# A change to a kernel

A Trainium2 kernel in Tile for eight cores. Each change is traced through the code before it is run; then its result is given, and at the end why.

## The inputs

From the reference program:

~~~python
kernel_name = 'mk_seq_postln_d1_jaxref_r8_63142f'
~~~

The reference program's inputs, by name, type and shape, before any split over the cores:

~~~text
L0_attn_x: bfloat16 [16, 512, 128]
L0_attn_Wq: bfloat16 [128, 128]
L0_attn_bq: bfloat16 [128]
L0_attn_Wk: bfloat16 [128, 128]
L0_attn_bk: bfloat16 [128]
L0_attn_Wv: bfloat16 [128, 128]
L0_attn_bv: bfloat16 [128]
L0_attn_Wo: bfloat16 [128, 128]
L0_attn_bo: bfloat16 [128]
L0_ffn_Wg: bfloat16 [128, 8]
L0_ffn_We: bfloat16 [8, 128, 128]
L0_ffn_be: bfloat16 [8, 128]
~~~

## The kernel

This version passes the check below. Lines that stand in the diff are not repeated here, as marked.

~~~python
# ... lines 1 to 5 stand in the diff
F32 = mybir.dt.float32
# ... lines 7 to 12 stand in the diff
def _consts():
    c = {}
    I = np.eye(128, dtype=np.float32)
# ... lines 16 to 38 stand in the diff
    nc = tc.nc
# ... lines 40 to 296 stand in the diff
~~~

## The check

Each version is built for the chip and then run in the instruction-level simulator with its race detector on. The run must end, and the outputs must be finite and agree with the reference within bounds. A version can fail by a data race, a semaphore race, a deadlock, NaN or inf, wrong values, a read of memory that it has not written, or a refusal by the build. The simulator fills memory that was never written with NaN and refuses most reads of bytes that still belong to an earlier tile. Tile gives a tile its slot at its first write; tiles of one tag take their slots in the order in which the code first writes them, while other ready work may be reordered; a deadlock over slots is found when the kernel is built.

## Change 1, to the kernel above

~~~diff
--- before.py
+++ after.py
@@ -1,5 +1,6 @@
 import numpy as np
 import ml_dtypes
+from contextlib import ExitStack
 import concourse.bass as bass
 from concourse import mybir
 BF = mybir.dt.bfloat16
@@ -7,6 +8,7 @@
 AF = mybir.ActivationFunctionType
 OP = mybir.AluOpType
 AX = mybir.AxisListType
+ET = mybir.EngineType
 bf16 = ml_dtypes.bfloat16
 def input_shard_spec():
     return {"L0_attn_x": (("core_a", "core_b", "hbm"), None, None)}
@@ -16,23 +18,26 @@
     R = np.zeros((128, 128), np.float32)
     for h in range(16):
         for d in range(8):
-            o2 = h * 8 + d
             if d < 4:
-                R[h * 8 + d + 4, o2] = -1.0
+                R[h * 8 + d + 4, h * 8 + d] = -1.0
             else:
-                R[h * 8 + d - 4, o2] = 1.0
+                R[h * 8 + d - 4, h * 8 + d] = 1.0
     C = I - 1.0 / 128
-    c["mats"] = np.concatenate([I, R, C, np.full((128, 1), 1 / 128, np.float32)], 1).astype(bf16)
+    row0 = np.zeros((128, 128), np.float32)
+    row0[0] = 1.0
+    c["mats"] = np.concatenate([I, R], 1).astype(bf16)
+    c["mats2"] = np.concatenate([C, np.zeros((128, 8)), np.full((128, 1), 1 / 128, np.float32), row0], 1).astype(bf16)
     theta = 1250.0 ** (-2.0 * np.arange(4) / 8)
     pos = np.arange(1, 513)
     ang = theta[:, None].astype(np.float32) * pos[None, :].astype(np.float32)
     cos = np.tile(np.cos(ang), (32, 1))
     sin = np.tile(np.sin(ang), (32, 1))
     s = 1 / np.sqrt(8.0)
-    c["cs"] = np.stack([cos * s, sin * s, cos, sin], 1).astype(bf16)
-    km = np.zeros((128, 4), np.float32)
+    cs = np.stack([cos * s, sin * s, cos, sin], 1).astype(bf16)
+    c["cs"] = np.stack([cs[:, :, :256], cs[:, :, 256:]], 0)
+    km = np.zeros((128, 16), np.float32)
     for p in range(128):
-        km[p, (p // 8) % 4] = 1
+        km[p, p // 8] = 1
     c["km"] = km
     return c
 def kernel(tc, ins, outs):
@@ -40,257 +45,374 @@
     K = _consts()
     x, out = ins["L0_attn_x"], outs[0]
     d_mats = nc.inline_tensor(K["mats"], name="c_mats")
+    d_mats2 = nc.inline_tensor(K["mats2"], name="c_mats2")
     d_cs = nc.inline_tensor(K["cs"], name="c_cs")
     d_km = nc.inline_tensor(K["km"], name="c_km")
-    from contextlib import ExitStack
+    W = {k: ins["L0_attn_" + k] for k in ("Wq", "Wk", "Wv", "Wo", "bq", "bk", "bv", "bo")}
     with ExitStack() as es:
         cp = es.enter_context(tc.sbuf_pool(name="const", bufs=1))
         wk = es.enter_context(tc.sbuf_pool(name="work", bufs=2))
         sm = es.enter_context(tc.sbuf_pool(name="small", bufs=2))
-        pp = es.enter_context(tc.sbuf_pool(name="ptiles", bufs=3))
+        pp = es.enter_context(tc.sbuf_pool(name="ptiles", bufs=12))
         ps_s = es.enter_context(tc.psum_pool(name="ps_s", bufs=2))
         ps_o = es.enter_context(tc.psum_pool(name="ps_o", bufs=1))
-        ps_m = es.enter_context(tc.psum_pool(name="ps_m", bufs=2))
-        mats = cp.tile([128, 385], BF, name="mats")
-        ident, rotm, cen = mats[:, 0:128], mats[:, 128:256], mats[:, 256:384]
-        xs = cp.tile([128, 2, 4, 128], BF, name="xs")
-        wq = cp.tile([128, 128], BF, name="wq")
-        wkk = cp.tile([128, 128], BF, name="wkk")
-        wv = cp.tile([128, 128], BF, name="wv")
-        wo = cp.tile([128, 128], BF, name="wo")
-        cs = cp.tile([128, 4, 512], BF, name="cs")
-        km = cp.tile([128, 4], F32, name="km")
+        ps_m = es.enter_context(tc.psum_pool(name="ps_m", bufs=3))
+        mats = cp.tile([128, 256], BF, name="mats")
+        ident, rotm = mats[:, 0:128], mats[:, 128:256]
+        M = cp.tile([128, 265], BF, name="M")
+        cen, row0 = M[:, 0:128], M[:, 137:265]
+        xs = [cp.tile([128, 2, 128], BF, name=f"xs{u}") for u in range(4)]
+        w_sb = {k: cp.tile([128, 128], BF, name="w" + k) for k in ("Wq", "Wk", "Wv", "Wo")}
+        cs = [cp.tile([128, 4, 256], BF, name=f"cs{i}") for i in range(2)]
+        km = cp.tile([128, 16], F32, name="km")
         we = cp.tile([128, 8, 128], BF, name="we")
-        M = cp.tile([128, 138], BF, name="M")
+        bcol = {k: cp.tile([128, 1], BF, name="c" + k) for k in ("bq", "bk", "bv", "bo")}
+        beS = cp.tile([128, 2, 128], BF, name="beS")
+        def ldx(eng, u):
+            eng.dma_start(out=xs[u][:], in_=x[u // 2, (u % 2) * 256:(u % 2) * 256 + 256].rearrange("(t p) d -> p t d", p=128))
+        def ldb(eng, k):
+            eng.dma_start(out=bcol[k][:], in_=W[k].rearrange("(p o) -> p o", o=1))
         nc.sync.dma_start(out=mats[:], in_=d_mats[:, :])
-        nc.scalar.dma_start(out=wq[:], in_=ins["L0_attn_Wq"][:, :])
-        nc.sync.dma_start(out=xs[:, 0], in_=x[0].rearrange("(p i) d -> p i d", i=4))
-        nc.scalar.dma_start(out=wkk[:], in_=ins["L0_attn_Wk"][:, :])
-        nc.sync.dma_start(out=cs[:], in_=d_cs[:, :, :])
-        nc.scalar.dma_start(out=wv[:], in_=ins["L0_attn_Wv"][:, :])
+        nc.scalar.dma_start(out=w_sb["Wq"][:], in_=W["Wq"][:, :])
+        ldx(nc.sync, 0)
+        nc.scalar.dma_start(out=w_sb["Wk"][:], in_=W["Wk"][:, :])
+        ldb(nc.sync, "bq")
+        ldb(nc.scalar, "bk")
+        nc.scalar.preload_act_table_set("natural_log_exp_and_others")
+        nc.sync.dma_start(out=cs[0][:], in_=d_cs[0])
         nc.sync.dma_start(out=km[:], in_=d_km[:, :])
-        bcol = cp.tile([128, 4], BF, name="bcol")
-        for n, k in enumerate(["bq", "bk", "bv", "bo"]):
-            nc.gpsimd.dma_start(out=bcol[:, n:n + 1], in_=ins["L0_attn_" + k].rearrange("(p o) -> p o", o=1))
-        nc.sync.dma_start(out=xs[:, 1], in_=x[1].rearrange("(p i) d -> p i d", i=4))
-        nc.scalar.dma_start(out=wo[:], in_=ins["L0_attn_Wo"][:, :])
-        nc.gpsimd.dma_start(out=M[:, 128:136], in_=ins["L0_ffn_Wg"][:, :])
+        nc.sync.dma_start(out=w_sb["Wv"][:], in_=W["Wv"][:, :])
+        ldx(nc.sync, 1)
+        nc.sync.dma_start(out=cs[1][:], in_=d_cs[1])
+        ldx(nc.sync, 2)
+        ldx(nc.sync, 3)
+        nc.sync.dma_start(out=M[:], in_=d_mats2[:, :])
+        nc.sync.dma_start(out=M[:, 128:136], in_=ins["L0_ffn_Wg"][:, :])
+        nc.sync.dma_start(out=w_sb["Wo"][:], in_=W["Wo"][:, :])
+        ldb(nc.sync, "bv")
+        ldb(nc.sync, "bo")
+        va = [cp.tile([128, 2, 16, 9], BF, name=f"va{u}") for u in range(4)]
+        kM = [cp.tile([128, 16, 256], BF, name=f"kM{u}") for u in range(4)]
+        for u in range(4):
+            nc.gpsimd.memset(va[u][:], 1.0)
+        for u in (1, 2, 3):
+            nc.gpsimd.memzero(kM[u][:])
         nc.gpsimd.dma_start(out=we[:], in_=ins["L0_ffn_We"].rearrange("e d h -> d e h"))
-        beS = cp.tile([32, 4, 128], BF, name="beS")
-        nc.vector.memset(beS[:], 0.0)
-        for i in range(4):
+        nc.gpsimd.memzero(beS[:])
+        for i in range(2):
             nc.gpsimd.dma_start(out=beS[8 * i:8 * i + 8, i, :], in_=ins["L0_ffn_be"][:, :])
-        ones = cp.tile([1, 512], BF, name="ones")
-        nc.vector.memset(ones[:], 1.0)
-        epsc = cp.tile([128, 1], F32, name="epsc")
-        nc.vector.memset(epsc[:], 1e-5)
-        def evac(o, i):
-            nc.vector.tensor_copy(out=o, in_=i)
+        epsc = cp.tile([128, 2], F32, name="epsc")
+        nc.vector.memset(epsc[:, 0:1], 1e-5)
+        nc.vector.memset(epsc[:, 1:2], 1e-10)
+        onesm = cp.tile([128, 128], BF, name="onesm")
+        nc.vector.memset(onesm[:], 1.0)
+        dpad = [cp.tile([128, 128], BF, name=f"dpad{i}") for i in range(2)]
+        for t in dpad:
+            nc.gpsimd.memzero(t[:])
+        brow = cp.tile([128, 138], BF, name="brow")
+        nc.gpsimd.memzero(brow[:])
         wqT = cp.tile([128, 256], BF, name="wqT")
         wkT = cp.tile([128, 256], BF, name="wkT")
         wvT = cp.tile([128, 128], BF, name="wvT")
         woM = cp.tile([128, 138], BF, name="woM")
-        for src, dst, rhs, n in ((wq, wqT, mats[:, 0:256], 256), (wkk, wkT, mats[:, 0:256], 256),
-                                 (wv, wvT, mats[:, 0:128], 128)):
-            p = ps_m.tile([128, 512], F32, name="m")
-            nc.tensor.matmul(p[:, :n], src[:], rhs, start=True, stop=True)
-            evac(dst[:], p[:, :n])
-        nc.vector.tensor_copy(out=M[:, 0:128], in_=cen)
-        nc.vector.tensor_copy(out=M[:, 136:137], in_=mats[:, 384:385])
-        p = ps_m.tile([128, 512], F32, name="m")
-        nc.tensor.matmul(p[:, :137], wo[:], M[:, :137], start=True, stop=True)
-        evac(woM[:, :137], p[:, :137])
         brot = cp.tile([128, 2], F32, name="brot")
-        p = ps_m.tile([128, 512], F32, name="m")
-        nc.tensor.matmul(p[:, :2], rotm, bcol[:, 0:2], start=True, stop=True)
-        evac(brot[:], p[:, :2])
-        bcf = cp.tile([128, 2], F32, name="bcf")
-        evac(bcf[:], bcol[:, 0:2])
-        brow = cp.tile([1, 138], BF, name="brow")
-        p = ps_m.tile([128, 512], F32, name="m")
-        nc.tensor.matmul(p[:1, :137], bcol[:, 3:4], M[:, :137], start=True, stop=False)
-        nc.tensor.matmul(p[:1, :137], bcol[:, 2:3], woM[:, :137], start=False, stop=True)
-        evac(brow[:, :137], p[:1, :137])
-        onesm = cp.tile([128, 128], BF, name="onesm")
-        nc.vector.memset(onesm[:], 1.0)
+        bres = cp.tile([128, 1], F32, name="bres")
         csg = cp.tile([128, 8], F32, name="csg")
-        p = ps_m.tile([128, 512], F32, name="m")
-        nc.tensor.matmul(p[:, :8], onesm[:], M[:, 128:136], start=True, stop=True)
-        evac(csg[:], p[:, :8])
-        xT = cp.tile([128, 2, 512], BF, name="xT")
-        qT = cp.tile([128, 2, 512], BF, name="qT")
-        kM = cp.tile([128, 2, 4, 512], BF, name="kM")
-        va = cp.tile([128, 2, 4, 16, 9], BF, name="va")
-        nc.gpsimd.memset(va[:], 1.0)
-        oT = cp.tile([128, 2, 512], BF, name="oT")
-        res = cp.tile([128, 2, 4, 128], BF, name="res")
-        def project(b):
-            p = ps_m.tile([128, 4, 128], BF, name="mt", tag="m")
-            for i in range(4):
-                nc.tensor.transpose(p[:, i], xs[:, b, i], ident)
-            evac(xT[:, b].rearrange("d (p i) -> d i p", i=4), p[:])
-            for src, bi, ci in ((wqT, 0, 0), (wkT, 1, 2)):
-                t = wk.tile([128, 2, 512], BF, name="ropet")
+        xT = [cp.tile([128, 256], BF, name=f"xT{u}") for u in range(4)]
+        qT = [cp.tile([128, 256], BF, name=f"qT{u}") for u in range(4)]
+        oT = [cp.tile([128, 256], BF, name=f"oT{u}") for u in range(4)]
+        res = [cp.tile([128, 2, 128], BF, name=f"res{u}") for u in range(4)]
+        every = [cp.tile([128, 8, 256], BF, name=f"every{u}") for u in range(4)]
+        def mt(shape, dt=F32, nm="m"):
+            return ps_m.tile(shape, dt, name=nm, tag="m")
+        def wprep(k, dst, n, act):
+            p = mt([128, 512])
+            nc.tensor.matmul(p[:, :n], w_sb[k][:], mats[:, :n], start=True, stop=True)
+            if act:
+                nc.scalar.copy(dst[:], p[:, :n])
+            else:
+                nc.vector.tensor_copy(out=dst[:], in_=p[:, :n])
+        def prep_late():
+            p = mt([128, 512])
+            nc.tensor.matmul(p[:, :137], w_sb["Wo"][:], M[:, :137], start=True, stop=True)
+            nc.tensor.matmul(p[:, 256:264], onesm[:], M[:, 128:136], start=True, stop=True)
+            nc.vector.tensor_copy(out=woM[:, :137], in_=p[:, :137])
+            nc.vector.tensor_copy(out=csg[:], in_=p[:, 256:264])
+            yield
+            yield
+            p = mt([128, 512])
+            nc.tensor.matmul(p[:1, :137], bcol["bo"][:], M[:, :137], start=True, stop=False)
+            nc.tensor.matmul(p[:1, :137], bcol["bv"][:], woM[:, :137], start=False, stop=True)
+            nc.vector.tensor_copy(out=brow[:1, :137], in_=p[:1, :137])
+            p = mt([128, 512])
+            nc.tensor.matmul(p[:, :1], cen, bcol["bo"][:], start=True, stop=False)
+            nc.tensor.matmul(p[:, :1], woM[:, 0:128], bcol["bv"][:], start=False, stop=True)
+            nc.vector.tensor_copy(out=bres[:], in_=p[:, :1])
+            yield
+        def proj(u, first=False):
+            half = u % 2
+            p = mt([128, 2, 128], BF, "mt")
+            for i in range(2):
+                nc.tensor.transpose(p[:, i], xs[u][:, i], ident)
+            nc.vector.tensor_copy(out=xT[u][:], in_=p[:].rearrange("a b c -> a (b c)"))
+            if not first:
+                yield
+            for src, bk, bi, ci in ((wqT, "bq", 0, 0), (wkT, "bk", 1, 2)):
+                p = mt([128, 2, 256])
                 for r in range(2):
-                    p = ps_m.tile([128, 512], F32, name="m")
-                    nc.tensor.matmul(p[:], src[:, r * 128:(r + 1) * 128], xT[:, b], start=True, stop=True)
-                    bias = (bcf if r == 0 else brot)[:, bi:bi + 1]
-                    nc.vector.scalar_tensor_tensor(t[:, r], p[:], bias, cs[:, ci + r], op0=OP.add, op1=OP.mult)
+                    nc.tensor.matmul(p[:, r], src[:, r * 128:(r + 1) * 128], xT[u][:], start=True, stop=True)
+                t = wk.tile([128, 2, 256], BF, name="ropet")
+                for r in range(2):
+                    bias = bcol[bk][:] if r == 0 else brot[:, bi:bi + 1]
+                    nc.vector.scalar_tensor_tensor(t[:, r], p[:, r], bias, cs[half][:, ci + r], op0=OP.add, op1=OP.mult)
                 if bi == 0:
-                    nc.vector.tensor_add(qT[:, b], t[:, 0], t[:, 1])
+                    nc.vector.tensor_add(qT[u][:], t[:, 0], t[:, 1])
                 else:
-                    kk = wk.tile([128, 512], BF, name="kk")
+                    kk = wk.tile([128, 256], BF, name="kk")
                     nc.vector.tensor_add(kk[:], t[:, 0], t[:, 1])
-                    for j in range(4):
-                        nc.vector.tensor_scalar(kM[:, b, j], kk[:], km[:, j:j + 1], None, op0=OP.mult)
-            p = ps_m.tile([128, 4, 128], F32, name="m4", tag="m")
-            for kb in range(4):
-                nc.tensor.matmul(p[:, kb], xT[:, b, kb * 128:(kb + 1) * 128], wvT[:], start=True, stop=True)
-            evac(va[:, b, :, :, 0:8], p[:].rearrange("p k (h d) -> p k h d", d=8))
-        def attention(b):
-            po = ps_o.tile([128, 4, 256], F32, name="po")
-            for gp in (0, 2):
-                for jp in (0, 2):
-                    pt = pp.tile([128, 5, 2, 512], BF, name="pt")
-                    for s in range(5):
-                        sc = ps_s.tile([128, 2, 512], F32, name="sc")
-                        for gi in range(2):
-                            g = gp + gi
-                            rows = slice(32 * g, 32 * g + 32)
-                            if s < 2:
-                                parts = [(jp + s, 0, 0)]
-                            elif s < 4:
-                                parts = [(jp + s - 2, 1, 0), (jp + s - 2, 3, 384)]
+                    if u == 0:
+                        for h in range(16):
+                            if h % 4 == 3:
+                                nc.scalar.activation(kM[u][:, h], kk[:], AF.Copy, scale=km[:, h:h + 1])
                             else:
-                                parts = [(jp, 2, 0), (jp + 1, 2, 256)]
-                            for j, kb, c0 in parts:
-                                n = 512 - 128 * kb
-                                nc.tensor.matmul(sc[:, gi, c0:c0 + n], kM[rows, b, j, kb * 128:(kb + 1) * 128],
-                                                 qT[rows, b, kb * 128:], start=True, stop=True)
-                        nc.scalar.activation(pt[:, s], sc[:], AF.Exp)
-                        if s < 2:
-                            v = pt[:, s, :, 0:128]
-                            pat = [[0, 2], [1, 128]]
-                        else:
-                            st = 384 if s < 4 else 256
-                            v = pt[:, s].rearrange("p g (c x) -> p g c x", x=128)[:, :, 0:(st // 128) + 1:st // 128, :]
-                            pat = [[0, 2], [0, 2], [1, 128]]
-                        nc.gpsimd.affine_select(out=v, in_=v, pattern=pat, compare_op=OP.is_ge, fill=0.0,
-                                                base=0, channel_multiplier=-1)
-                    for gi in range(2):
-                        for jj in range(2):
-                            h = 4 * (gp + gi) + jp + jj
-                            for qt in range(4):
-                                for kb in range(qt + 1):
-                                    if kb == 0:
-                                        blk = pt[:, jj, gi, qt * 128:(qt + 1) * 128]
-                                    elif kb == 1:
-                                        blk = pt[:, 2 + jj, gi, (qt - 1) * 128:qt * 128]
-                                    elif kb == 2:
-                                        blk = pt[:, 4, gi, jj * 256 + (qt - 2) * 128:jj * 256 + (qt - 1) * 128]
-                                    else:
-                                        blk = pt[:, 2 + jj, gi, 384:512]
-                                    nc.tensor.matmul(po[:, qt, h * 9:h * 9 + 9], blk, va[:, b, kb, h, :],
-                                                     start=(kb == 0), stop=(kb == qt))
-            pov = po[:, :, 0:144].rearrange("p t (h d) -> p t h d", d=9)
-            rs = sm.tile([128, 4, 16], F32, name="rs")
-            nc.vector.reciprocal(rs[:], pov[:, :, :, 8])
-            on = wk.tile([128, 4, 16, 8], BF, name="on")
-            nc.vector.tensor_tensor(on[:], pov[:, :, :, 0:8], rs[:].unsqueeze(3).to_broadcast([128, 4, 16, 8]), op=OP.mult)
-            p = ps_m.tile([128, 4, 128], BF, name="mt", tag="m")
-            for qt in range(4):
-                nc.tensor.transpose(p[:, qt], on[:, qt].rearrange("p h d -> p (h d)"), ident)
-            evac(oT[:, b], p[:].rearrange("p a c -> p (a c)"))
-        def ffn(b):
-            p = ps_m.tile([128, 512], F32, name="m")
-            nc.tensor.matmul(p[:], brow[:, 0:128], ones[:], start=True, stop=False)
-            nc.tensor.matmul(p[:], cen, xT[:, b], start=False, stop=False)
-            nc.tensor.matmul(p[:], woM[:, 0:128], oT[:, b], start=False, stop=True)
-            rcT = wk.tile([128, 512], BF, name="rcT")
-            evac(rcT[:], p[:])
-            rcTv = rcT[:].rearrange("d (p i) -> d i p", i=4)
-            xTv = xT[:, b].rearrange("d (p i) -> d i p", i=4)
-            oTv = oT[:, b].rearrange("d (p i) -> d i p", i=4)
-            rc = wk.tile([128, 4, 137], F32, name="rc")
-            for i2 in range(2):
-                p = ps_m.tile([128, 2, 256], F32, name="m2", tag="m")
-                for ii in range(2):
-                    i = i2 * 2 + ii
-                    nc.tensor.matmul(p[:, ii, :137], ones[:, 0:128], brow[:, :137], start=True, stop=False)
-                    nc.tensor.matmul(p[:, ii, :137], xTv[:, i], M[:, :137], start=False, stop=False)
-                    nc.tensor.matmul(p[:, ii, :137], oTv[:, i], woM[:, :137], start=False, stop=True)
-                evac(rc[:, i2 * 2:i2 * 2 + 2], p[:, :, :137])
-            st = sm.tile([128, 4, 6], F32, name="st")
-            mv = sm.tile([128, 4, 2], F32, name="mv")
-            for i in range(4):
-                nc.vector.bn_stats(st[:, i], rc[:, i, 0:128])
+                                nc.vector.tensor_scalar(kM[u][:, h], kk[:], km[:, h:h + 1], None, op0=OP.mult)
+                            if h == 3:
+                                yield
+                    else:
+                        for h in range(16):
+                            nc.sync.dma_start(out=kM[u][8 * h:8 * h + 8, h], in_=kk[8 * h:8 * h + 8, :])
+                if not first:
+                    yield
+            p = mt([128, 2, 128])
+            for kb in range(2):
+                nc.tensor.matmul(p[:, kb], xT[u][:, kb * 128:(kb + 1) * 128], wvT[:], start=True, stop=True)
+            nc.vector.tensor_copy(out=va[u][:, :, :, 0:8], in_=p[:].rearrange("p k (h d) -> p k h d", d=8))
+            yield
+        def ffn(u, tail=False):
+            xTu, oTu = xT[u], oT[u]
+            p = mt([128, 512])
+            nc.tensor.matmul(p[:, :256], cen, xTu[:], start=True, stop=False)
+            nc.tensor.matmul(p[:, :256], woM[:, 0:128], oTu[:], start=False, stop=True)
+            rcT = wk.tile([128, 256], BF, name="rcT")
+            nc.vector.tensor_scalar(rcT[:], p[:, :256], bres[:], None, op0=OP.add)
+            rcv = rcT[:].rearrange("d (p i) -> d i p", i=2)
+            xv = xTu[:].rearrange("d (p i) -> d i p", i=2)
+            ov = oTu[:].rearrange("d (p i) -> d i p", i=2)
+            yield
+            r = mt([128, 2, 256])
+            for i in range(2):
+                nc.tensor.matmul(r[:, i, :137], row0, brow[:, :137], start=True, stop=False)
+                nc.tensor.matmul(r[:, i, :137], xv[:, i], M[:, :137], start=False, stop=False)
+                nc.tensor.matmul(r[:, i, :137], ov[:, i], woM[:, :137], start=False, stop=True)
+            B = [128, 2, 8]
+            lg = sm.tile(B, F32, name="lg")
+            mean = sm.tile([128, 2], F32, name="mean")
+            st = sm.tile([128, 2, 6], F32, name="st")
+            mv = sm.tile([128, 2, 2], F32, name="mv")
+            for i in range(2):
+                nc.vector.bn_stats(st[:, i], r[:, i, 0:128])
+            nc.vector.tensor_copy(out=mean[:], in_=r[:, :, 136])
+            for i in range(2):
                 nc.vector.bn_aggr(mv[:, i], st[:, i])
-            rstd = sm.tile([128, 4], F32, name="rstd")
-            nc.scalar.activation(rstd[:], mv[:, :, 1], AF.Ln, bias=epsc[:])
-            nc.scalar.activation(rstd[:], rstd[:], AF.Exp, scale=-0.5)
-            B48 = [128, 4, 8]
-            lg = sm.tile(B48, F32, name="lg")
-            nc.vector.tensor_tensor(lg[:], csg[:].unsqueeze(1).to_broadcast(B48), rc[:, :, 136:137].to_broadcast(B48), op=OP.mult)
-            nc.vector.tensor_tensor(lg[:], rc[:, :, 128:136], lg[:], op=OP.subtract)
-            nc.vector.tensor_tensor(lg[:], lg[:], rstd[:].unsqueeze(2).to_broadcast(B48), op=OP.mult)
-            top = sm.tile(B48, F32, name="top")
-            for i in range(4):
+            nc.vector.tensor_tensor(lg[:], csg[:].unsqueeze(1).to_broadcast(B), mean[:].unsqueeze(2).to_broadcast(B), op=OP.mult)
+            nc.vector.tensor_tensor(lg[:], r[:, :, 128:136], lg[:], op=OP.subtract)
+            yield
+            lnv = sm.tile([128, 2], F32, name="lnv")
+            rstd = sm.tile([128, 2], F32, name="rstd")
+            std = sm.tile([128, 2], F32, name="std")
+            nc.scalar.activation(lnv[:], mv[:, :, 1], AF.Ln, bias=epsc[:, 0:1])
+            nc.scalar.activation(rstd[:], lnv[:], AF.Exp, scale=-0.5)
+            nc.scalar.activation(std[:], lnv[:], AF.Exp, scale=0.5)
+            top = sm.tile(B, F32, name="top")
+            for i in range(2):
                 nc.vector.max(top[:, i], lg[:, i])
-            e = sm.tile(B48, F32, name="e")
-            nc.vector.tensor_tensor(e[:], lg[:], top[:, :, 0:1].to_broadcast(B48), op=OP.subtract)
-            nc.scalar.activation(e[:], e[:], AF.Exp)
-            sel = sm.tile(B48, F32, name="sel")
-            nc.vector.tensor_tensor(sel[:], lg[:], top[:, :, 1:2].to_broadcast(B48), op=OP.is_ge)
-            nc.vector.tensor_tensor(e[:], e[:], sel[:], op=OP.mult)
-            den = sm.tile([128, 4], F32, name="den")
-            nc.vector.reduce_sum(den[:], e[:], axis=AX.X)
-            nc.vector.reciprocal(den[:], den[:])
-            disp = sm.tile(B48, BF, name="disp")
-            nc.vector.tensor_tensor(disp[:], e[:], den[:].unsqueeze(2).to_broadcast(B48), op=OP.mult)
-            dr = sm.tile(B48, F32, name="dr")
-            nc.vector.tensor_tensor(den[:], den[:], rstd[:], op=OP.mult)
-            nc.vector.tensor_tensor(dr[:], e[:], den[:].unsqueeze(2).to_broadcast(B48), op=OP.mult)
-            y = wk.tile([128, 4, 128], BF, name="y")
-            for i in range(4):
-                nc.vector.tensor_scalar(y[:, i], rc[:, i, 0:128], rstd[:, i:i + 1], None, op0=OP.mult)
-            p = ps_m.tile([32, 128], BF, name="mt2", tag="m")
-            nc.tensor.transpose(p[:], disp[:].rearrange("p a c -> p (a c)"), ident)
-            dT = sm.tile([32, 128], BF, name="dT")
-            evac(dT[:], p[:])
-            prod = wk.tile([128, 4, 8, 128], BF, name="prod")
-            for i in range(4):
+            e = sm.tile(B, F32, name="e")
+            for i in range(2):
+                nc.vector.tensor_scalar(e[:, i], lg[:, i], top[:, i, 0:1], rstd[:, i:i + 1], op0=OP.subtract, op1=OP.mult)
+            yield
+            ee = sm.tile(B, F32, name="ee")
+            nc.scalar.activation(ee[:], e[:], AF.Exp)
+            em = sm.tile(B, F32, name="em")
+            den = sm.tile([128, 2], F32, name="den")
+            for i in range(2):
+                nc.vector.scalar_tensor_tensor(em[:, i], lg[:, i], top[:, i, 1:2], ee[:, i], op0=OP.is_ge, op1=OP.mult)
+            nc.vector.reduce_sum(den[:], em[:], axis=AX.X)
+            rden = sm.tile([128, 2], F32, name="rden")
+            nc.vector.reciprocal(rden[:], den[:])
+            disp = sm.tile(B, F32, name="disp")
+            nc.vector.tensor_tensor(disp[:], em[:], rden[:].unsqueeze(2).to_broadcast(B), op=OP.mult)
+            dp = dpad[u % 2]
+            nc.vector.tensor_tensor(dp[:, 0:16].rearrange("p (a b) -> p a b", b=8), disp[:], std[:].unsqueeze(2).to_broadcast(B), op=OP.mult)
+            yield
+            prod = wk.tile([128, 2, 8, 128], BF, name="prod")
+            for i in range(2):
                 for eh in range(2):
-                    p = ps_m.tile([128, 4, 128], F32, name="m4", tag="m")
-                    nc.tensor.matmul(p[:], rcTv[:, i], we[:, eh * 4:eh * 4 + 4], start=True, stop=True)
-                    nc.vector.tensor_tensor(prod[:, i, eh * 4:eh * 4 + 4], p[:],
-                                            dr[:, i, eh * 4:eh * 4 + 4].unsqueeze(2).to_broadcast([128, 4, 128]), op=OP.mult)
-            acc = ps_m.tile([128, 4, 128], F32, name="m4", tag="m")
-            for i in range(4):
-                nc.tensor.matmul(acc[:, i], dT[:], beS[:, i], start=True, stop=False)
-                nc.tensor.matmul(acc[:, i], ident, y[:, i], start=False, stop=False)
+                    p = mt([128, 4, 128])
+                    nc.tensor.matmul(p[:], rcv[:, i], we[:, eh * 4:eh * 4 + 4], start=True, stop=True)
+                    if tail and i == 1 and eh == 1:
+                        for k in range(4):
+                            nc.scalar.activation(prod[:, i, eh * 4 + k], p[:, k], AF.Copy, scale=disp[:, i, eh * 4 + k:eh * 4 + k + 1])
+                    else:
+                        nc.vector.tensor_tensor(prod[:, i, eh * 4:eh * 4 + 4], p[:],
+                                                disp[:, i, eh * 4:eh * 4 + 4].unsqueeze(2).to_broadcast([128, 4, 128]), op=OP.mult)
+                    yield
+            p = mt([128, 128], BF, "mt")
+            nc.tensor.transpose(p[:], dp[:], ident)
+            dT = sm.tile([128, 128], BF, name="dT")
+            nc.vector.tensor_copy(out=dT[:], in_=p[:])
+            yield
+            acc = mt([128, 2, 128])
+            for i in range(2):
+                nc.tensor.matmul(acc[:, i], rcv[:, i], ident, start=True, stop=False)
+                nc.tensor.matmul(acc[:, i], dT[:], beS[:, i], start=False, stop=False)
                 for ex in range(8):
                     nc.tensor.matmul(acc[:, i], ident, prod[:, i, ex], start=False, stop=(ex == 7))
-            z = acc
-            st2 = sm.tile([128, 4, 6], F32, name="st2")
-            mv2 = sm.tile([128, 4, 2], F32, name="mv2")
-            for i in range(4):
-                nc.vector.bn_stats(st2[:, i], z[:, i])
+                if i == 0:
+                    yield
+            st2 = sm.tile([128, 2, 6], F32, name="st2")
+            mv2 = sm.tile([128, 2, 2], F32, name="mv2")
+            for i in range(2):
+                nc.vector.bn_stats(st2[:, i], acc[:, i])
+            for i in range(2):
                 nc.vector.bn_aggr(mv2[:, i], st2[:, i])
-            rstd2 = sm.tile([128, 4], F32, name="rstd2")
-            nc.scalar.activation(rstd2[:], mv2[:, :, 1], AF.Ln, bias=epsc[:])
-            nc.scalar.activation(rstd2[:], rstd2[:], AF.Exp, scale=-0.5)
-            for i in range(4):
-                nc.vector.tensor_scalar(res[:, b, i], z[:, i], mv2[:, i, 0:1], rstd2[:, i:i + 1], op0=OP.subtract, op1=OP.mult)
-            every = cp.tile([128, 8, 512], BF, name=f"every{b}")
-            with tc.collective(replica_groups=[list(range(8))], shared_outs=[every[:]], sems=1) as cc:
+            vv = sm.tile([128, 2], F32, name="vv")
+            nc.vector.scalar_tensor_tensor(vv[:], mv[:, :, 1], 1e-5, mv2[:, :, 1], op0=OP.mult, op1=OP.add)
+            yield
+            nc.scalar.activation(vv[:], vv[:], AF.Ln, bias=epsc[:, 1:2])
+            rstd2 = sm.tile([128, 2], F32, name="rstd2")
+            nc.scalar.activation(rstd2[:], vv[:], AF.Exp, scale=-0.5)
+            for i in range(2):
+                nc.vector.tensor_scalar(res[u][:, i], acc[:, i], mv2[:, i, 0:1], rstd2[:, i:i + 1], op0=OP.subtract, op1=OP.mult)
+            with tc.collective(replica_groups=[list(range(8))], shared_outs=[every[u][:]], sems=1) as cc:
                 (recv,) = cc.sems
-                inc = cc.remote_dma_broadcast_einops(every[:], res[:, b].rearrange("p i d -> p (i d)"), remote_sem=recv, repeat="R p f -> S p R f")
-                cc.wait_inc(recv, inc, acquire=[every[:]])
-            ov = out.rearrange("(r c) (p i) d -> c p r (i d)", c=2, i=4)
-            nc.sync.dma_start(out=ov[b], in_=every[:])
-        project(0)
-        project(1)
-        attention(0)
-        attention(1)
-        ffn(0)
-        ffn(1)
+                inc = cc.remote_dma_broadcast_einops(every[u][:], res[u][:].rearrange("p i d -> p (i d)"), remote_sem=recv, repeat="R p f -> S p R f")
+                cc.wait_inc(recv, inc, acquire=[every[u][:]])
+            ovw = out.rearrange("(r c) (h p i) d -> c h p r (i d)", c=2, h=2, i=2)
+            nc.sync.dma_start(out=ovw[u // 2, u % 2], in_=every[u][:])
+            yield
+        def unit_steps(u):
+            H = u % 2
+            st = []
+            for hb in (0, 8):
+                if H == 0:
+                    for g in (0, 4):
+                        st.append([(hb + g + i, 0, i * 256, 256) for i in range(4)])
+                    st.append([(hb + i, 1, i * 128, 128) for i in range(8)])
+                else:
+                    for g in (0, 4):
+                        for kb in range(3):
+                            st.append([(hb + g + i, kb, i * 256, 256) for i in range(4)])
+                    st.append([(hb + i, 3, i * 128, 128) for i in range(8)])
+            return st
+        steps = []
+        for u in range(4):
+            us = unit_steps(u)
+            for k, s in enumerate(us):
+                steps.append((u, s, k == len(us) - 1))
+        pts = {}
+        blk = {}
+        po_t = {}
+        def emit_scores(n):
+            u, s, _ = steps[n]
+            H = u % 2
+            sc = ps_s.tile([128, 1024], F32, name="sc")
+            for h, kb, c0, w in s:
+                ku = (u // 2) * 2 + kb // 2
+                nc.tensor.matmul(sc[:, c0:c0 + w], kM[ku][:, h, (kb % 2) * 128:(kb % 2) * 128 + 128],
+                                 qT[u][:, 256 - w:], start=True, stop=True)
+            return sc
+        def emit_exp(n, sc):
+            u, s, _ = steps[n]
+            H = u % 2
+            pt = pp.tile([128, 1024], BF, name="pt")
+            nc.scalar.activation(pt[:], sc[:], AF.Exp)
+            pts[n] = pt
+            kb = s[0][1]
+            for h, kb, c0, w in s:
+                blk[(u, h, kb)] = (n, c0, w)
+            if kb // 2 == H:
+                w = s[0][3]
+                v = pt[:].rearrange("p (c x) -> p c x", x=w)[:, :, 0:128]
+                nc.gpsimd.affine_select(out=v, in_=v, pattern=[[0, 1024 // w], [1, 128]], compare_op=OP.is_ge,
+                                        fill=0.0, base=0, channel_multiplier=-1)
+        def pv_groups(n):
+            u, s, _ = steps[n]
+            H = u % 2
+            return [(u, kb, h) for h, kb, c0, w in s if kb // 2 == H]
+        def emit_pv(g):
+            u, qt, h = g
+            if u not in po_t:
+                po_t[u] = ps_o.tile([128, 2, 16, 9], F32, name="po")
+            po = po_t[u]
+            for kb in range(qt + 1):
+                n, c0, w = blk[(u, h, kb)]
+                off = c0 + (0 if w == 128 else 128 * (qt % 2))
+                ku = (u // 2) * 2 + kb // 2
+                nc.tensor.matmul(po[:, qt % 2, h, :], pts[n][:, off:off + 128], va[ku][:, kb % 2, h, :],
+                                 start=(kb == 0), stop=(kb == qt))
+        def finish_unit(u):
+            po = po_t[u]
+            rs = sm.tile([128, 2, 16], F32, name="rs")
+            nc.vector.reciprocal(rs[:], po[:, :, :, 8])
+            on = wk.tile([128, 2, 16, 8], BF, name="on")
+            nc.vector.tensor_tensor(on[:], po[:, :, :, 0:8], rs[:].unsqueeze(3).to_broadcast([128, 2, 16, 8]), op=OP.mult)
+            yield
+            p = mt([128, 2, 128], BF, "mt")
+            for i in range(2):
+                nc.tensor.transpose(p[:, i], on[:, i].rearrange("p h d -> p (h d)"), ident)
+            nc.vector.tensor_copy(out=oT[u][:], in_=p[:].rearrange("a b c -> a (b c)"))
+            yield
+        from collections import deque
+        bg = deque()
+        def pump(k):
+            while k > 0 and bg:
+                try:
+                    next(bg[0])
+                    k -= 1
+                except StopIteration:
+                    bg.popleft()
+        with tc.manual_schedule(engines={ET.PE, ET.Activation, ET.DVE}):
+            wprep("Wq", wqT, 256, True)
+            g0 = proj(0, first=True)
+            wprep("Wk", wkT, 256, True)
+            p = mt([128, 512])
+            nc.tensor.matmul(p[:, 0:1], rotm, bcol["bq"][:], start=True, stop=True)
+            nc.tensor.matmul(p[:, 1:2], rotm, bcol["bk"][:], start=True, stop=True)
+            nc.vector.tensor_copy(out=brot[:], in_=p[:, :2])
+            next(g0)
+            sc = emit_scores(0)
+            wprep("Wv", wvT, 128, False)
+            for _ in g0:
+                pass
+            bg.append(proj(1))
+            bg.append(prep_late())
+            bg.append(proj(2))
+            bg.append(proj(3))
+            N = len(steps)
+            pvq = deque()
+            for n in range(N):
+                emit_exp(n, sc)
+                if n + 1 < N:
+                    sc = emit_scores(n + 1)
+                cnt = 0
+                while pvq and pvq[0][0] <= n - 1 and cnt < 10:
+                    _, g = pvq.popleft()
+                    if g[0] == "fin":
+                        bg.append(finish_unit(g[1]))
+                        bg.append(ffn(g[1], tail=(g[1] == 3)))
+                    else:
+                        emit_pv(g)
+                        cnt += g[1] + 1
+                for g in pv_groups(n):
+                    pvq.append((n, g))
+                if steps[n][2]:
+                    pvq.append((n, ("fin", steps[n][0])))
+                pump(1)
+            while pvq:
+                _, g = pvq.popleft()
+                if g[0] == "fin":
+                    bg.append(finish_unit(g[1]))
+                    bg.append(ffn(g[1], tail=(g[1] == 3)))
+                else:
+                    emit_pv(g)
+            pump(10000)
~~~

### Trace

1. Hunks in order.
 - Imports and `ET`: an `ExitStack` import and an engine enum.
 - `_consts`: `mats` becomes [128,256], new `mats2` [128,265] holds C, 8 zero columns, 1/128 and `row0`; `cs` is split in two halves; `km` grows to 16 columns.
 - Pools: `pt` gets 12 slots; `ps_s` 2, `ps_o` 1, `ps_m` 3.
 - Loads: `xs`, `cs`, biases and weights become separate tiles; `kM`, `va`, `qT`, `oT`, `res`, `every` are per unit u = 0..3.
 - Compute: `proj`, `prep_late`, `ffn`, `finish_unit` become generators in the deque `bg`. Scores, exps and PV products are emitted by step, under `tc.manual_schedule(engines={ET.PE, ET.Activation, ET.DVE})`.
 - Output: four collectives and four stores in place of two.

2. PSUM space. `sc` is 1024 F32 = 4096 B = 2 banks, two slots make 4. `po` is 2*16*9 = 288 F32 = 1152 B, 1 bank. `ps_m` tiles reach 512 F32 = 1 bank, three slots. 4 + 1 + 3 = 8 banks, which the Trainium skill gives as the whole of PSUM per partition. No refusal arises here.

3. SBUF. `kM` is 4 * 8192 B, `pt` 12 * 2048 B, `every` 4 * 4096 B, `prod` 2 * 4096 B; these come to about 80 KiB and the rest is small, far below the limit.

4. New operands. `epsc[:, 1:2]`, `bres`, `brot` are F32 columns; `bcol` is a bf16 column. In `e`, `top[:, i, 0:1]` and `rstd[:, i:i + 1]` are both F32, so the equal-dtype rule for two pointer scalars holds. GpSimd touches `pt`, `va`, `kM`, all SBUF.

5. Does `M` lose the router columns? `M[:]` is loaded from `d_mats2` and then `M[:, 128:136]` from Wg. The two writes overlap, and Tile tracks the write-after-write between them. Column 136 holds 1/128 and 137:265 holds `row0`, matching the slices. `brow` is zeroed whole before row 0 is written, so `row0` with `brow` adds a finite bias row.

6. Is each block-masked `kM` for u = 1..3 complete? It is zeroed, then each `kM[u][8 * h:8 * h + 8, h]` is copied from the same rows of `kk`. Sixteen heads times 8 rows cover 128 partitions. For u = 0 the `km` column does the same by multiplication.

7. Step numbering. An even unit has per `hb` two kb=0 steps and one kb=1 step: 6 in all. An odd unit has per `hb` 2*3 + 1 = 7: 14 in all. So u0 is 0–5, u1 is 6–19, u2 is 20–25, u3 is 26–39, N = 40.

8. Background order. `pump(1)` runs once per n. `proj(1)` yields after `xT`, after q, after k, and at its end: 4 yields, n = 0..3. `prep_late` yields three times: n = 4, 5, 6. `proj(2)` takes n = 7..10, `proj(3)` n = 11..14. Scores for u1 start at `emit_scores(6)`, issued at n = 5, after `proj(1)`; those for u2 are issued at n = 19 and those for u3 at n = 25. Every `kM` and `qT` is therefore written in code before its read.

9. PV queue for u0, with the limit of `cnt < 10`.
 - n=0 adds 4 groups. n=1 pops 4 and adds 4. n=2 pops 4 and adds 8 of cost 2.
 - n=3 pops 5 and adds 4. n=4 pops the last 3 (6) and 4 more (10), adds 4. n=5 pops 4, adds 8 and `("fin", 0)`.
 - n=6 pops 5. n=7 pops 3 and then `fin`, so `bg.append(finish_unit(0))` comes behind `proj(2)` and `proj(3)`.
 The first piece of `finish_unit(0)`, with `nc.vector.reciprocal(rs[:], po[:, :, :, 8])`, is thus emitted at the pump of n = 15.

10. When is `po` of u1 first written? Step 6 is kb 0 and step 7 kb 1, neither in `kb // 2 == 1`. Step 8 is kb 2 and queues four groups `(1, 2, h)`. At n = 9 the test `pvq[0][0] <= n - 1` reads 8 <= 8, so `emit_pv` runs, makes `po_t[1]` and issues its matmul with `start=(kb == 0)`. That is six pumps ahead of the reads of `po_t[0]`.

11. Can that matmul get a slot? `ps_o` has `bufs=1` and both tiles carry the name `po`. The slot of `po_t[0]` is released only after all its accessors, and these include the reciprocal and the `on` multiply of n = 15. So the PE write at n = 9 waits for a DVE instruction of n = 15.

12. Can DVE reach that instruction? DVE is listed in `manual_schedule`, as PE is, so code order is taken to hold on both. Ahead of the reciprocal on DVE stand the pieces of `proj(2)` from the pumps of n = 9 on and all of `proj(3)`. At n = 9 the pump runs the third piece of `proj(2)`: `nc.tensor.matmul(p[:, r], src[...], xT[u][:], ...)` for k, followed by DVE's `scalar_tensor_tensor`. Those matmuls stand on PE behind the blocked PV matmul. DVE waits on PE there, PE waits on DVE's reciprocal. The cycle is closed.

13. Could a free reordering dissolve it? The reciprocal depends only on PV matmuls of u0, all issued by n = 7, so an unconstrained scheduler could hoist it ahead of the `proj(2)` work. The manual schedule over PE, Activation and DVE speaks against that. No other engine reads `po`, and no second `po` slot exists.

14. Other places. `pt` with 12 slots: u1 step 6 is last read with kb=2 and kb=3 groups of its half, the latter queued at step 12, so a delay of several steps fits. `dpad` alternates on u % 2, ordered by tracked dependencies. `acc[:, i]` groups open one after the other in one bank, the second after the first is complete, which the flag rules allow.

15. Weighing. Values, spaces and operands show no fault. The single-slot `po` written for u1 at n = 9, before the u0 readers of n = 15 on in-order engines, blocks on every run and would be found over slots at the build. The remaining doubt is how strictly `manual_schedule` holds the order. The forecast is a deadlock.

Verdict before the run: it deadlocks (chance of passing: 8 in 100).

### Result

The version deadlocked.

~~~text
concourse.bass_interp.DeadlockException: Deadlock detected!
Tile po_466 (needed by I-467, InstMatmult from kernel.py::351) is waiting for a slot of tag 'po' (without tag= or offset=, a tile's tag is its name) of pool 'ps_o' (bufs=1); all of that tag's slots are held by po_293.
If the tiles on a line above must be live at the same time, raise bufs= for their tag or give some of them another tag.
Core 0, ins I-468, InstMatmult from kernel.py::351 deadlocked waiting for instruction I-467, InstMatmult from kernel.py::351 to start in instruction I-468
Core 0, ins I-469, InstMatmult from kernel.py::351 deadlocked waiting for instruction I-468, InstMatmult from kernel.py::351 to start in instruction I-469
Core 0, ins I-474, InstMatmult from kernel.py::351 deadlocked waiting for instruction I-473, InstMatmult from kernels/tile_own_5
~~~

## Trying a fix

Steps 9 to 12 found it: `po_466`, needed by matmul I-467, is `po_t[1]`; `po_293` is `po_t[0]`, holding the only `ps_o` slot. A repair must emit both `po` reads when `fin` is popped: at n=22 unit 2's groups follow `fin` in the same loop.

~~~diff
--- before.py
+++ after.py
@@ -357,10 +357,11 @@
             on = wk.tile([128, 2, 16, 8], BF, name="on")
             nc.vector.tensor_tensor(on[:], po[:, :, :, 0:8], rs[:].unsqueeze(3).to_broadcast([128, 2, 16, 8]), op=OP.mult)
-            yield
-            p = mt([128, 2, 128], BF, "mt")
-            for i in range(2):
-                nc.tensor.transpose(p[:, i], on[:, i].rearrange("p h d -> p (h d)"), ident)
-            nc.vector.tensor_copy(out=oT[u][:], in_=p[:].rearrange("a b c -> a (b c)"))
-            yield
+            def rest():
+                p = mt([128, 2, 128], BF, "mt")
+                for i in range(2):
+                    nc.tensor.transpose(p[:, i], on[:, i].rearrange("p h d -> p (h d)"), ident)
+                nc.vector.tensor_copy(out=oT[u][:], in_=p[:].rearrange("a b c -> a (b c)"))
+                yield
+            return rest()
         from collections import deque
         bg = deque()
~~~

Both reads of `po` are now emitted at the call, before any later unit's PV matmul, so the slot wait points backwards in code. PSUM stays at 8 banks. `on` lives longer: unit 2 needs a slot at n=27, when unit 0's transposes of n=15 are past; unit 3 follows unit 1's of n=29, so two suffice. `pt` peaks near 10 of 12. What remains is a value or collective fault that the deadlock hid. Chance of passing: 87 in 100.

The patched version passed the check.

The pass confirms that the new order of `finish_unit` removes the slot deadlock and that no fault the check sees lay behind it; the patched version was not run on a chip. The patch cures the fault, giving up only the deferral of two DVE instructions per unit. "must emit both `po` reads when `fin` is popped" is too strong: anywhere before the next unit's first `emit_pv` is enough, n = 9 after unit 0. "unit 1's of n=29" is one trip late: in the patched version `rest()` of unit 0 takes n = 15 and the 12 pieces of `ffn(0)` take n = 16 to 27, so unit 1's transposes are emitted at n = 28. Two `on` slots still suffice.

## Why change 1 failed

The rule: a tile's first write needs a slot of its tag, and one held by an earlier tile comes free only after all that tile's accessors, its last readers included. With `bufs=1` and a kept code order, those readers must not stand behind work that itself waits for the new tile's first write; emitting them before that write ensures this. Before the change `attention(0)` emitted its reciprocal and multiply itself, ahead of every PV matmul of `attention(1)`, so one slot was enough. The printed message shows only PE instructions, so which DVE wait closes the cycle comes from the code; that moving the two readers ahead was enough shows that their place in the order was the fault.

On a chip. The build stops while the instructions are being ordered, so no program exists and nothing reaches a chip.

The trace in hindsight. Step 11 decided it, with the counts of steps 8 to 10. Recounting the pops, yields and step numbers gives the same values.

Step 1 slips in a detail without effect: the four weights were separate tiles before the change too.

Steps 12 and 13 rested on a guess that `manual_schedule` keeps code order on PE and DVE, since its body is not printed. The result settles that the slot of po_293 was not released before I-467, so its two readers were not both hoisted ahead; the printed message does not show the DVE wait itself. The values and reads of steps 5 and 6 and the accumulation groups of step 14 were not checked in this version; the patched version passed with the lines that they concern unchanged.

To carry over. Where generators defer work in a manually ordered kernel, find the trip that emits the last reader of each single-slot tile and the trip that first writes the next tile of that tag. If the write comes first, check whether the reader's engine waits for work queued behind that write.
